# Perceiver block with cross-attention, grouped causal self-attention and gated feed-forward

A Trainium2 kernel in raw Bass, and a series of changes to it. Each change is traced through the code, then its result is given.

The kernel takes 256 tokens through 16-head cross-attention over 4096 context rows, causal self-attention in four key/value groups of four query heads, and a gated feed-forward in four units. The sync engine streams chunks into `f_ring`; the scalar engine writes a high part and the vector engine a low part of each, and `three_pass` on the tensor engine multiplies the parts into PSUM banks. The scalar engine also evacuates banks and runs Exp and Silu, the vector engine does maxima, normalisation and additions, and gpsimd sets constants and copies value slices. Each engine runs its own instruction stream with hardware loops. Only counting semaphores order the streams: an instruction increments one when it completes, and waits compare it with a target that is a constant or computed from the chunk, head, group or unit index.

## The inputs

The reference program's inputs, by name, type and shape:

~~~text
x: float32 [1, 256, 512]
ctx_2048: float32 [1, 4096, 512]
L0_xattn_wq: float32 [512, 512]
L0_xattn_bq: float32 [512]
L0_xattn_wkv: float32 [1024, 512]
L0_xattn_bkv: float32 [1024]
L0_xattn_wp: float32 [512, 512]
L0_xattn_bp: float32 [512]
L0_attn_weight_qkv: float32 [3072, 512]
L0_attn_weight_proj: float32 [512, 2048]
L0_ffn_w_gate_up: float32 [4096, 512]
L0_ffn_w_down: float32 [512, 2048]
~~~

## The kernel

This version passes the check below. Parts that the changes do not touch are left out, as marked.

~~~python
from contextlib import ExitStack
import numpy as np
import concourse.bass as bass
from concourse import mybir
F32 = mybir.dt.float32
F32R = mybir.dt.float32r
BF16 = mybir.dt.bfloat16
ALU = mybir.AluOpType
ACT = mybir.ActivationFunctionType
AX = mybir.AxisListType
P = 128
N = 256
NT = N // P
D = 512
KT = D // P
M = 4096
H = 16
DH = D // H
HPG = P // DH
SPLIT_ROWS = 3 * DH
MAX_ROWS = 2
MT = M // P
CHUNKS = MT // 4
CW = 4 * N
XSCALE = float(DH) ** -0.5
NKV = 4
QPG = 4
HD = 128
SSCALE = float(HD) ** -0.5
MASKED = -3.0e38
MAGIC = 12582912.0
QMAX = 127.0
QMIN_SCALE = 1e-8
EPS = 1e-5
CTX0 = 2
NCTX = M // D
SK = CTX0 + NCTX
SV = SK + 1
SQ0 = SK + 2
FF0 = SQ0 + 2 * NKV
FF_UNITS = 4
NSTREAM = FF0 + 3 * FF_UNITS
class Order:
    def __init__(self, eng, sem):
        self.eng, self.sem, self.base, self.n, self.start = eng, sem, 0, 0, 0
    def step(self, instruction):
        instruction.then_inc(self.sem, 1)
        self.n += 1
        self.eng.wait_ge(self.sem, self.base + self.n)
    def enter(self, done_before, i, steps):
        self.base, self.n, self.steps = done_before + i * steps, 0, steps
    def leave(self, done_before, iterations):
        assert self.n == self.steps, (self.n, self.steps)
        self.base, self.n = done_before + iterations * self.steps, 0
def positive(value):
    return not isinstance(value, int) or value > 0
def wait(eng, sem, value):
    if positive(value):
        eng.wait_ge(sem, value)
def perceiver(nc, x_in, stream, wq_in, wp_in, bias_cols, bias_rows, out):
    with ExitStack() as ctx:
        def sem(name):
            return ctx.enter_context(nc.semaphore(name))
        def sb(name, shape, dt, scope=None):
            return (scope or ctx).enter_context(nc.sbuf_tensor(name, shape, dt))
        kh_dram = nc.dram_tensor("kh_scratch", [D, M], F32, kind="Internal").ap()
        kl_dram = nc.dram_tensor("kl_scratch", [D, M], F32, kind="Internal").ap()
        qh_dram = nc.dram_tensor("qh_scratch", [D, N], F32, kind="Internal").ap()
        ql_dram = nc.dram_tensor("ql_scratch", [D, N], F32, kind="Internal").ap()
# ... lines 70 to 152 left out
        ps = ctx.enter_context(nc.psum_tensor("ps", [P, 8, 512], F32))
        def bank(i):
            return ps[:, i, :]
# ... lines 156 to 193 left out
        def slot(s):
            return s % 2 if s < FF0 else (s - FF0 + 2) % 3
        def uses(s):
            return sum(slot(r) == slot(s) for r in range(s + 1))
        def load(sp, s, which):
            sp.dma_start(f_ring[which][:], stream[s]).then_inc(f_loaded[which], 16)
        def parts(s, which):
            if isinstance(s, int) and s < CTX0:
                return wkv_h[s], wkv_l[s]
            return h_ring[which], l_ring[which]
        def high(act, s, which, loads):
            act.wait_ge(f_loaded[which], 16 * loads)
            nc.scalar.copy(parts(s, which)[0][:], f_ring[which][:]).then_inc(h_ready, 1)
        def low(dve, s, which):
            h, l = parts(s, which)
            dve.wait_ge(h_ready, s + 1)
            nc.vector.tensor_tensor(l[:], f_ring[which][:], h[:].bitcast(F32),
                                    ALU.subtract).then_inc(l_ready, 1)
        def three_pass(out_ap, lh, ll, rh, rl, start, stop):
            nc.tensor.matmul(out_ap, lh, rh, start=start, stop=False)
            nc.tensor.matmul(out_ap, lh, rl, start=False, stop=False)
            return nc.tensor.matmul(out_ap, ll, rh, start=False, stop=stop)
# ... lines 216 to 235 left out
        def quantize_tokens(order, values):
            quantize(order, values[:], amax[:], tok_s[:], tok_inv[:], NT)
            nc.vector.tensor_scalar_max(tok_q[:], values[:], -QMAX).then_inc(quant_ready, 1)
# ... lines 239 to 246 left out
        def _(sp):
# ... lines 248 to 255 left out
            def store_q():
                for g in range(KT):
                    sp.wait_ge(qh_ready, g + 1)
                    sp.dma_start(qh_dram[g * P:(g + 1) * P, :], qh_buf[:, g, :]).then_inc(q_stored, 16)
                    sp.wait_ge(ql_ready, g + 1)
                    sp.dma_start(ql_dram[g * P:(g + 1) * P, :], ql_buf[:, g, :]).then_inc(q_stored, 16)
            def context_chunk(i, k):
                c = 2 * i + k
                sp.wait_ge(l_ready, c + 4)
                load(sp, c + 5, 1 - k)
                if isinstance(i, int) and c == 1:
                    store_q()
                for g in range(KT):
                    sp.wait_ge(kh_evac, 4 * c + g + 1)
                    sp.dma_start(kh_dram[g * P:(g + 1) * P, bass.ts(c, D)],
                                 kh_buf[:, g, :].bitcast(F32)).then_inc(k_stored[g], 16)
                    sp.wait_ge(kl_evac, 4 * c + g + 1)
                    sp.dma_start(kl_dram[g * P:(g + 1) * P, bass.ts(c, D)],
                                 kl_buf[:, g, :].bitcast(F32)).then_inc(k_stored[g], 16)
# ... lines 275 to 282 left out
            def load_q(to, done, h):
                for r, src in enumerate((qh_dram, qh_dram, ql_dram)):
                    sp.dma_start(to[r * DH:(r + 1) * DH, :].bitcast(F32), src[bass.ts(h, DH), :]).then_inc(done, 16)
            def load_k(p, h, quarter):
                at = slice(quarter * M // 4, (quarter + 1) * M // 4)
                for r, src in enumerate((kh_dram, kl_dram, kh_dram)):
                    sp.dma_start(k_stack[p][r * DH:(r + 1) * DH, at].bitcast(F32),
                                 src[bass.ts(h, DH), at]).then_inc(ks_loaded[p][quarter], 16)
            for h in range(2):
                load_q(q_max[h], qm_loaded[h], h)
# ... lines 293 to 309 left out
            load_head_after(H - 3, 1)
            with sp.Fori(0, (FF0 - SK) // 2 - 2) as i:
                for k in range(2):
                    sp.wait_ge(l_ready, 2 * i + SK + 3 + k)
# ... lines 314 to 316 left out
            for s in (FF0 + 1, FF0 + 2):
                sp.wait_ge(l_ready, s - 2)
                load(sp, s, slot(s))
            with sp.Fori(1, FF_UNITS) as u:
                for k, which in enumerate((2, 0, 1)):
                    sp.wait_ge(l_ready, 3 * u + FF0 + k - 2)
                    load(sp, 3 * u + FF0 + k, which)
            for t in range(NT):
                sp.wait_ge(down_added, NT * (FF_UNITS - 1) + t + 1)
                sp.dma_start(out[t * P:(t + 1) * P, :], x_cur[:, t, :]).then_inc(out_stored, 16)
            sp.wait_ge(out_stored, 16 * NT)
        @block.gpsimd
        def _(pool):
            order = Order(pool, pool_order)
            order.step(nc.gpsimd.memset(minus_half[:], -0.5))
            for tile in (ident, ident_b, pick):
                order.step(nc.gpsimd.memset(tile[:], 0.0))
            nc.gpsimd.memset(ones[:], 1.0).then_inc(consts_ready, 1)
            for tile in (ident, ident_b):
                nc.gpsimd.affine_select(out=tile[:], in_=tile[:], compare_op=ALU.not_equal, fill=1.0, base=0,
                                        pattern=[[-1, P]], channel_multiplier=1).then_inc(consts_ready, 1)
            for first in (0, 64):
                order.step(nc.gpsimd.affine_select(out=pick[:], in_=pick[:], compare_op=ALU.not_equal, fill=1.0,
                                                   base=-first, pattern=[[-1, DH + 1]], channel_multiplier=1))
            pool.wait_ge(var_ready, 1)
            nc.gpsimd.tensor_tensor(rstd[:], var_eps[:], minus_half[:], ALU.pow).then_inc(rstd_ready, 1)
            pool.wait_ge(ks_loaded[0][0], 48)
            nc.gpsimd.memset(o_t[:], 0.0).then_inc(ones_set, 1)
            for i in range(2):
                pool.wait_ge(ones_set, 2 * i + 1)
                nc.gpsimd.memset(v_head[i][:, :, DH:DH + 1], 1.0).then_inc(ones_set, 1)
                pool.wait_ge(ones_set, 2 * i + 2)
                nc.gpsimd.memset(k_stack[i][SPLIT_ROWS:P, :].bitcast(F32), 1.0).then_inc(ones_set, 1)
            pool.wait_ge(ones_set, 5)
            def copy_v(h, p):
                wait(pool, pv_done, 8 * h - 8)
                nc.gpsimd.tensor_copy(v_head[p][:, :, 0:DH], v_all[:, h, :, :]).then_inc(vh_ready, 1)
            for h in range(2):
                copy_v(h, h)
            with pool.Fori(1, H // 2) as i:
                copy_v(2 * i, 0)
                copy_v(2 * i + 1, 1)
            pool.wait_ge(o_done, NT * H)
            order.step(nc.gpsimd.memset(mask[:], 0.0))
            nc.gpsimd.affine_select(out=mask[:], in_=mask[:], compare_op=ALU.is_ge, fill=MASKED, base=0,
                                    pattern=[[P, NT], [-1, N]], channel_multiplier=1).then_inc(mask_ready, 1)
            pool.wait_ge(var_ready, 2)
            nc.gpsimd.tensor_tensor(rstd[:], var_eps[:], minus_half[:], ALU.pow).then_inc(rstd_ready, 1)
            pool.wait_ge(linl_ready, 4)
            def copy_group(g):
                wait(pool, av_done, 4 * g)
                nc.gpsimd.tensor_copy(vg_h[:], vs_h[:, :, bass.ts(g, HD)].bitcast(F32)).then_inc(vg_ready, 1)
                nc.gpsimd.tensor_copy(vg_l[:], vs_l[:, :, bass.ts(g, HD)].bitcast(F32)).then_inc(vg_ready, 1)
            copy_group(0)
            with pool.Fori(1, NKV) as g:
                copy_group(g)
            pool.wait_ge(var_ready, 3)
            nc.gpsimd.tensor_tensor(rstd[:], var_eps[:], minus_half[:], ALU.pow).then_inc(rstd_ready, 1)
        @block.scalar
        def _(act):
            act.dma_start(x_cur[:], x_in.rearrange("(t p) d -> p t d", p=P)).then_inc(x_loaded, 16)
            for half in range(2):
                act.dma_start((o_all, w_raw)[half][:], wq_in.rearrange("(o p) i -> p o i", p=P)[
                    :, 2 * half:2 * half + 2, :]).then_inc(w_loaded[half], 16)
            act.dma_start(biases[:], bias_cols).then_inc(rows_loaded, 16)
# ... lines 382 to 385 left out
            def evacuate_transposed(count, banks, to):
                act.wait_ge(tr_done, count)
                for i, b in enumerate(banks):
                    per = KT // len(banks)
                    nc.scalar.copy(to[:, per * i:per * (i + 1), :].rearrange("p k n -> p (k n)"),
                                   bank(b).bitcast(BF16)).then_inc(tr_evac, 1)
            def context_chunk(i, k):
                c = 2 * i + k
                wait(act, k_done, 4 * c)
                high(act, c + 3, 1 - k, i + 2 + k)
                for mt in range(4):
                    act.wait_ge(v_done, 4 * c + mt + 1)
                    nc.scalar.copy(v_all[:, :, 4 * c + mt, :],
                                   bank(2 + mt % 2).rearrange("p (h d) -> p h d", d=DH)).then_inc(v_evac, 1)
                if isinstance(i, int) and c == 0:
                    evacuate_transposed(1, (4,), tok_t)
                    evacuate_transposed(2, (5, 6), wq_t)
                    act.wait_ge(rows_loaded, 48)
                if isinstance(i, int) and c == 1:
                    evacuate_transposed(3, (7, 4), wp_t)
                    act.wait_ge(row_done, 1)
                    nc.scalar.copy(swp_row[:], bank(5)).then_inc(row_evac, 1)
                    act.wait_ge(row_done, 2)
                    nc.scalar.copy(sx_row[:], bank(6)[:, 0:N]).then_inc(row_evac, 1)
                for g in range(KT):
                    act.wait_ge(k_done, 4 * c + g + 1)
                    wait(act, k_stored[g], 32 * c)
                    nc.scalar.activation(kh_buf[:, g, :], bank(g % 2), ACT.Identity,
                                         bias=biases[:, KT + g:KT + g + 1]).then_inc(kh_evac, 1)
            context_chunk(0, 0)
            context_chunk(0, 1)
            with act.Fori(1, NCTX // 2) as i:
                context_chunk(i, 0)
                context_chunk(i, 1)
            act.wait_ge(k_done, KT * NCTX)
            high(act, SV, 1, uses(SV))
            def exponentials(h):
                for c in range(CHUNKS):
                    act.wait_ge(s_done, 8 * h + c + 1)
                    wait(act, pv_done, 8 * h + c - 3)
                    nc.scalar.activation(p_ring[:, c % 4, :], ps[:, 2 * (c % 2):2 * (c % 2) + 2, :].rearrange(
                        "p b n -> p (b n)"), ACT.Exp, scale=XSCALE).then_inc(exp_done, 1)
            exponentials(0)
            with act.Fori(1, H) as h:
                exponentials(h)
            evacuate_transposed(4, (4,), tok_t)
            def normalized_high(nth):
                for u in range(2):
                    act.wait_ge(xt_done, 2 * nth + u + 1)
                    nc.scalar.copy(xt_h[:, 2 * u:2 * u + 2, :].rearrange("p k n -> p (k n)"),
                                   bank(6 + u)).then_inc(xth_ready, 1)
            def flat(ap):
                return ap.rearrange("p a n -> p (a n)")
            normalized_high(0)
            for u in range(2):
                act.wait_ge(lin_done, 1 + u)
                nc.scalar.copy(flat(kt_h[:, 2 * u:2 * u + 2, :]), bank(4 + u)).then_inc(linh_ready, 1)
            high(act, SQ0, 0, uses(SQ0))
            for t in range(NT):
                act.wait_ge(lin_done, 3 + t)
                nc.scalar.copy(vs_h[:, t, :], bank(4 + t)).then_inc(linh_ready, 1)
            high(act, SQ0 + 1, 1, uses(SQ0 + 1))
            for u in range(2):
                act.wait_ge(lin_done, 5 + u)
                nc.scalar.copy(flat(qt_h[:, 2 * u:2 * u + 2, :]), bank(4 + u)).then_inc(linh_ready, 1)
            def group(g, more):
                def exponential(j):
                    act.wait_ge(bias_ready, 4 * g + j + 1)
                    for st in range(NT):
                        nc.scalar.activation(probs[:, j % 2, st, :], probs[:, j % 2, st, :], ACT.Exp,
                                             bias=s_bias[:, j % 2, st:st + 1], scale=SSCALE,
                                             accum_out=s_sum[:, j % 2, st:st + 1]).then_inc(pe_ready, 1)
                def transposed_high(j):
                    act.wait_ge(pt_done, 4 * g + j + 1)
                    if j > 0:
                        act.wait_ge(av_done, 4 * g + j)
                    nc.scalar.copy(flat(pt_h[:]), bank(2)).then_inc(pth_ready, 1)
                def output_high(j):
                    act.wait_ge(av_done, 4 * g + j + 1)
                    nc.scalar.copy(ot_h[:, j, :], bank(3)[:, 0:N]).then_inc(oth_ready, 1)
                def next_query(u):
                    act.wait_ge(lin_done, 2 * g + 7 + u)
                    act.wait_ge(sc_done, 4 * g + 2 * u + 2)
                    nc.scalar.copy(flat(qt_h[:, 2 * u:2 * u + 2, :]), bank(4 + u)).then_inc(linh_ready, 1)
                exponential(0)
                exponential(1)
                if more:
                    next_query(0)
                    act.wait_ge(lin_done, 6)
                    high(act, 2 * g + SQ0 + 2, 0, g + SQ0 // 2 + 2)
                transposed_high(0)
                exponential(2)
                transposed_high(1)
                output_high(0)
                exponential(3)
                transposed_high(2)
                if more:
                    next_query(1)
                output_high(1)
                transposed_high(3)
                output_high(2)
                output_high(3)
                if more:
                    act.wait_ge(lin_done, 2 * g + 8)
                    high(act, 2 * g + SQ0 + 3, 1, g + SQ0 // 2 + 2)
            with act.Fori(0, NKV - 1) as g:
                group(g, True)
            high(act, FF0, 2, uses(FF0))
            act.wait_ge(pp_done, NT * (NKV - 1))
            high(act, FF0 + 1, 0, uses(FF0 + 1))
            group(NKV - 1, False)
            act.wait_ge(pp_done, NT * NKV)
            high(act, FF0 + 2, 1, uses(FF0 + 2))
            normalized_high(1)
            def unit(u, more):
                for v in range(2):
                    act.wait_ge(gu_done, 4 * u + 2 * v + 1)
                    nc.scalar.activation(gate[:, v, :], bank(v), ACT.Silu).then_inc(gate_ready, 1)
                    act.wait_ge(hid_ready, 2 * u + v + 1)
                    nc.scalar.copy(flat(ht_h[:, 2 * v:2 * v + 2, :]), hid[:, v, :]).then_inc(hth_ready, 1)
                    if more:
                        act.wait_ge(gu_done, 4 * u + 2 * v + 2)
                        high(act, 3 * u + FF0 + 3 + v, (2, 0)[v], u + (2, uses(FF0 + 1) + 1)[v])
                if more:
                    act.wait_ge(down_done, 2 * u + 2)
                    high(act, 3 * u + FF0 + 5, 1, u + uses(FF0 + 2) + 1)
            with act.Fori(0, FF_UNITS - 1) as u:
                unit(u, True)
            unit(FF_UNITS - 1, False)
        @block.vector
        def _(dve):
# ... lines 517 to 558 left out
            def context_chunk(i, k):
                c = 2 * i + k
                low(dve, c + 3, 1 - k)
                if isinstance(i, int) and c == 1:
                    for nth in (2, 3):
                        quantize_weight_half(nth, wp_s)
                    weight_and_token_rows()
                    split_queries()
                for g in range(KT):
                    dve.wait_ge(kh_evac, 4 * c + g + 1)
                    nc.vector.scalar_tensor_tensor(out=kl_buf[:, g, :], in0=bank(g % 2),
                                                   scalar=biases[:, KT + g:KT + g + 1],
                                                   in1=kh_buf[:, g, :].bitcast(F32), op0=ALU.add,
                                                   op1=ALU.subtract).then_inc(kl_evac, 1)
# ... lines 573 to 575 left out
            context_chunk(0, 1)
            with dve.Fori(1, NCTX // 2) as i:
                context_chunk(i, 0)
                context_chunk(i, 1)
            order = Order(dve, dve_order_b)
            def chunk_maxima(h, first, last):
                for j in range(first, last):
                    dve.wait_ge(max_done, 16 * h + j + 1)
                    nc.vector.reduce_max(m_part[:, j // NT, j % NT:j % NT + 1], bank(4 + j % 2),
                                         AX.X).then_inc(max_read, 1)
            def minus_maximum(h, p):
                dve.wait_ge(max_read, 16 * h + 16)
                order.step(nc.vector.tensor_reduce(neg_m[:], m_part[:].rearrange("p c t -> p t c"), axis=AX.X,
                                                   op=ALU.max, negate=True))
                order.step(nc.vector.tensor_copy(neg_hl[:, :, 0].bitcast(F32R), neg_m[:]))
                nc.vector.tensor_tensor(neg_hl[:, :, 1], neg_m[:], neg_hl[:, :, 0],
                                        ALU.subtract).then_inc(negm_ready, 1)
                dve.wait_ge(mrow_done, h + 1)
                nc.vector.tensor_copy(q_stack[p][SPLIT_ROWS:SPLIT_ROWS + MAX_ROWS, :],
                                      bank(7)[SPLIT_ROWS:SPLIT_ROWS + MAX_ROWS, 0:N]).then_inc(mrow_ready, 1)
            def evacuate_output(h):
                dve.wait_ge(pv_done, 8 * h + 8)
                for at in (0, 64):
                    nc.vector.tensor_copy(o_t[at:at + DH + 1, :], bank(6)[at:at + DH + 1, 0:N]).then_inc(ot_evac, 1)
            def normalize_output(h):
                dve.wait_ge(merge_done, h + 1)
                order.step(nc.vector.reciprocal(r_den[:], bank(7).rearrange("p (t c) -> p t c", c=64)[:, 0:NT, DH]))
                for t in range(NT):
                    nc.vector.tensor_scalar(o_all[:, t, bass.ts(h, DH)], bank(7)[:, 64 * t:64 * t + DH],
                                            r_den[:, t:t + 1], None, ALU.mult).then_inc(o_done, 1)
            chunk_maxima(0, 0, 16)
            minus_maximum(0, 0)
            low(dve, SV, 1)
            dve.wait_ge(ones_set, 5)
            chunk_maxima(1, 0, 16)
            minus_maximum(1, 1)
            def head(h, p):
                evacuate_output(h - 1)
                chunk_maxima(h + 1, 0, 9)
                normalize_output(h - 1)
                chunk_maxima(h + 1, 9, 16)
                minus_maximum(h + 1, 1 - p)
            with dve.Fori(0, H // 2 - 1) as i:
                order.enter(4, i, 6)
                head(2 * i + 1, 1)
                head(2 * i + 2, 0)
                order.leave(4, H // 2 - 1)
            for h in (H - 2, H - 1):
                evacuate_output(h)
                normalize_output(h)
            dve.wait_ge(o_done, NT * H)
            for t in range(NT):
                order.step(nc.vector.tensor_tensor(o_all[:, t, :], o_all[:, t, :], bv_row[:], ALU.add))
            quantize_tokens(order, o_all)
            for t in range(NT):
                dve.wait_ge(proj_done, t + 1)
                order.step(nc.vector.scalar_tensor_tensor(out=x_hat[:, t, :], in0=bank(t), scalar=tok_s[:, t:t + 1],
                                                          in1=swp_row[:], op0=ALU.mult, op1=ALU.mult))
                order.step(nc.vector.tensor_tensor(x_cur[:, t, :], x_cur[:, t, :], x_hat[:, t, :], ALU.add))
            layer_norm(dve, order, 2).then_inc(xhat_ready, 1)
            def flat(ap):
                return ap.rearrange("p a n -> p (a n)")
            def low_of(to, whole, high_part, done):
                nc.vector.tensor_tensor(to, whole, high_part.bitcast(F32), ALU.subtract).then_inc(done, 1)
            def normalized_low(nth):
                for u in range(2):
                    dve.wait_ge(xth_ready, 2 * nth + u + 1)
                    low_of(flat(xt_l[:, 2 * u:2 * u + 2, :]), bank(6 + u), flat(xt_h[:, 2 * u:2 * u + 2, :]),
                           xtl_ready)
# ... lines 645 to 652 left out
            low(dve, SQ0 + 1, 1)
            for u in range(2):
                dve.wait_ge(linh_ready, 5 + u)
                low_of(flat(qt_l[:, 2 * u:2 * u + 2, :]), bank(4 + u), flat(qt_h[:, 2 * u:2 * u + 2, :]), linl_ready)
            dve.wait_ge(mask_ready, 1)
            order = Order(dve, dve_order_c)
            def group(g, more):
                def mask_and_maximum(j):
                    dve.wait_ge(sc_done, 4 * g + j + 1)
                    if j >= 2:
                        dve.wait_ge(pt_done, 4 * g + j - 1)
                    nc.vector.tensor_tensor(probs[:, j % 2], bank(j % 2).rearrange("p (t n) -> p t n", n=N),
                                            mask[:], ALU.add).then_inc(sc_read, 1)
                    dve.wait_ge(sc_read, 4 * g + j + 1)
                    order.step(nc.vector.tensor_reduce(s_max[:, j % 2, :], probs[:, j % 2], axis=AX.X, op=ALU.max,
                                                       negate=True))
                    nc.vector.tensor_scalar_mul(s_bias[:, j % 2, :], s_max[:, j % 2, :], SSCALE).then_inc(bias_ready, 1)
                def normalize(j):
                    dve.wait_ge(pe_ready, 8 * g + 2 * j + 2)
                    order.step(nc.vector.reciprocal(s_inv[:, j % 2, :], s_sum[:, j % 2, :]))
                    for st in range(NT):
                        ins = nc.vector.tensor_scalar(probs[:, j % 2, st, :], probs[:, j % 2, st, :],
                                                      s_inv[:, j % 2, st:st + 1], None, ALU.mult)
                        ins.then_inc(pn_ready, 1)
                def transposed_low(j):
                    dve.wait_ge(pth_ready, 4 * g + j + 1)
                    low_of(flat(pt_l[:]), bank(2), flat(pt_h[:]), ptl_ready)
                def output_low(j):
                    dve.wait_ge(oth_ready, 4 * g + j + 1)
                    low_of(ot_l[:, j, :], bank(3)[:, 0:N], ot_h[:, j, :], otl_ready)
                def next_query(u):
                    dve.wait_ge(linh_ready, 2 * g + 7 + u)
                    low_of(flat(qt_l[:, 2 * u:2 * u + 2, :]), bank(4 + u), flat(qt_h[:, 2 * u:2 * u + 2, :]),
                           linl_ready)
                mask_and_maximum(0)
                mask_and_maximum(1)
                normalize(0)
                if more:
                    next_query(0)
                mask_and_maximum(2)
                transposed_low(0)
                normalize(1)
                transposed_low(1)
                output_low(0)
                mask_and_maximum(3)
                if more:
                    low(dve, 2 * g + SQ0 + 2, 0)
                normalize(2)
                transposed_low(2)
                if more:
                    next_query(1)
                output_low(1)
                normalize(3)
                transposed_low(3)
                output_low(2)
                output_low(3)
                if more:
                    low(dve, 2 * g + SQ0 + 3, 1)
                for t in range(NT):
                    dve.wait_ge(pp_done, 2 * g + t + 1)
                    nc.vector.tensor_tensor(x_cur[:, t, :], x_cur[:, t, :], bank(6 + t), ALU.add).then_inc(pp_added, 1)
                    dve.wait_ge(pp_added, 2 * g + t + 1)
            with dve.Fori(0, NKV - 1) as g:
                order.enter(0, g, 8)
# ... lines 717 to 725 left out
            def unit(u, more):
                for v in range(2):
                    dve.wait_ge(gate_ready, 2 * u + v + 1)
                    dve.wait_ge(gu_done, 4 * u + 2 * v + 2)
                    nc.vector.tensor_tensor(hid[:, v, :], gate[:, v, :], bank(2 + v), ALU.mult).then_inc(hid_ready, 1)
                    dve.wait_ge(hth_ready, 2 * u + v + 1)
                    low_of(flat(ht_l[:, 2 * v:2 * v + 2, :]), hid[:, v, :], flat(ht_h[:, 2 * v:2 * v + 2, :]),
                           htl_ready)
                    if more:
                        low(dve, 3 * u + FF0 + 3 + v, (2, 0)[v])
                if more:
                    low(dve, 3 * u + FF0 + 5, 1)
                for t in range(NT):
                    dve.wait_ge(down_done, 2 * u + t + 1)
                    nc.vector.tensor_tensor(x_cur[:, t, :], x_cur[:, t, :], bank(4 + t), ALU.add).then_inc(down_added, 1)
                    dve.wait_ge(down_added, 2 * u + t + 1)
            with dve.Fori(0, FF_UNITS - 1) as u:
                unit(u, True)
            unit(FF_UNITS - 1, False)
        @block.tensor
        def _(pe):
            def at128(t):
                return slice(t * P, (t + 1) * P)
            def split_chunk(s):
                pe.wait_ge(h_ready, s + 1)
                pe.wait_ge(l_ready, s + 1)
# ... lines 752 to 758 left out
            def prepare_queries():
                pe.wait_ge(consts_ready, 3)
                pe.wait_ge(quant_ready, 1)
                transpose_tokens().then_inc(tr_done, 1)
                pe.wait_ge(w_used, 2)
                transpose_weights((5, 6)).then_inc(tr_done, 1)
# ... lines 765 to 782 left out
            def context_chunk(i, k):
                c = 2 * i + k
                split_chunk(c + CTX0)
                for mt in range(4):
                    wait(pe, v_evac, 4 * c + mt - 1)
                    for kt in range(KT):
                        last = three_pass(bank(2 + mt % 2), h_ring[k][:, kt, at128(mt)], l_ring[k][:, kt, at128(mt)],
                                          wkv_h[1][:, kt, :], wkv_l[1][:, kt, :], kt == 0, kt == KT - 1)
                    last.then_inc(v_done, 1)
                if isinstance(i, int) and c == 0:
                    prepare_queries()
                if isinstance(i, int) and c == 1:
                    project_queries()
                for g in range(KT):
                    wait(pe, kl_evac, 4 * c + g - 1)
                    for kt in range(KT):
                        last = three_pass(bank(g % 2), wkv_h[0][:, kt, at128(g)], wkv_l[0][:, kt, at128(g)],
                                          h_ring[k][:, kt, :], l_ring[k][:, kt, :], kt == 0, kt == KT - 1)
                    last.then_inc(k_done, 1)
            context_chunk(0, 0)
            context_chunk(0, 1)
            with nc.tensor.Fori(1, NCTX // 2) as i:
                context_chunk(i, 0)
                context_chunk(i, 1)
            def maximum_pass(h, p, loads, first, last):
                for j in range(first, last):
                    mc, t = j // NT, j % NT
                    if j == 0:
                        pe.wait_ge(qm_loaded[p], 48 * loads)
                    if j % 4 == 0:
                        pe.wait_ge(ks_loaded[p][j // 4], 48 * loads)
                    wait(pe, max_read, 16 * h + j - 1)
                    nc.tensor.matmul(bank(4 + j % 2), q_max[p][0:SPLIT_ROWS, at128(t)],
                                     k_stack[p][0:SPLIT_ROWS, mc * D:(mc + 1) * D], start=True,
                                     stop=True).then_inc(max_done, 1)
            def maximum_rows(h):
                pe.wait_ge(negm_ready, h + 1)
                wait(pe, o_done, NT * h - NT)
                for t in range(NT):
                    last = nc.tensor.matmul(bank(7)[SPLIT_ROWS:SPLIT_ROWS + MAX_ROWS, at128(t)], neg_hl[:, t, :],
                                            ident[:], start=True, stop=True)
                last.then_inc(mrow_done, 1)
            def merge(h):
                pe.wait_ge(ot_evac, 2 * h + 2)
                for t in range(NT):
                    last = nc.tensor.matmul(bank(7)[:, 64 * t:64 * t + DH + 1], o_t[0:64 + DH + 1, at128(t)],
                                            pick[0:64 + DH + 1, :], start=True, stop=True)
                last.then_inc(merge_done, 1)
            def scores(h, p, loads, c):
                if c == 0:
                    pe.wait_ge(mrow_ready, h + 1)
                    pe.wait_ge(qs_loaded[p], 48 * loads)
                wait(pe, exp_done, 8 * h + c - 1)
                for k in range(4):
                    last = nc.tensor.matmul(ps[:, 2 * (c % 2) + k // 2, (k % 2) * N:(k % 2 + 1) * N],
                                            k_stack[p][0:SPLIT_ROWS + MAX_ROWS, at128(4 * c + k)],
                                            q_stack[p][0:SPLIT_ROWS + MAX_ROWS, :], start=True, stop=True)
                last.then_inc(s_done, 1)
            def values(h, p, c):
                pe.wait_ge(exp_done, 8 * h + c + 1)
                if c == 0:
                    pe.wait_ge(vh_ready, h + 1)
                    wait(pe, ot_evac, 2 * h)
                for k in range(4):
                    t = 4 * c + k
                    last = nc.tensor.matmul(bank(6)[64 * (k % 2):64 * (k % 2) + DH + 1, 0:N], v_head[p][:, t, :],
                                            p_ring[:, c % 4, k * N:(k + 1) * N], start=t < 2, stop=t >= MT - 2)
                last.then_inc(pv_done, 1)
            MAX_AT = (0, 3, 6, 9, 12, 14, 16, 16, 16)
            def head(h, p, loads, next_loads, merges=True):
                for c in range(CHUNKS):
                    scores(h, p, loads, c)
                    if merges and c == 2:
                        merge(h - 1)
                    if next_loads is not None:
                        maximum_pass(h + 1, 1 - p, next_loads, MAX_AT[c], MAX_AT[c + 1])
                        if c == CHUNKS - 1:
                            maximum_rows(h + 1)
                    if c > 0:
                        values(h, p, c - 1)
                values(h, p, CHUNKS - 1)
            maximum_pass(0, 0, 1, 0, 16)
            maximum_rows(0)
            pe.wait_ge(ones_set, 5)
            head(0, 0, 1, 1, merges=False)
            with nc.tensor.Fori(0, H // 2 - 1) as i:
# ... lines 869 to 890 left out
            def project_to_columns(w, u, to):
                for v in range(2):
                    for kt in range(KT):
                        last = three_pass(to[:, v * N:(v + 1) * N], h_ring[w][:, kt, at128(2 * u + v)],
                                          l_ring[w][:, kt, at128(2 * u + v)], xt_h[:, kt, :], xt_l[:, kt, :],
                                          kt == 0, kt == KT - 1)
                return last
# ... lines 898 to 906 left out
                                      h_ring[1][:, kt, :], l_ring[1][:, kt, :], kt == 0, kt == KT - 1)
                last.then_inc(lin_done, 1)
            split_chunk(SQ0)
            for u in range(2):
                pe.wait_ge(linl_ready, 3 + u)
                project_to_columns(0, u, bank(4 + u)).then_inc(lin_done, 1)
            def group(g, more):
                def scores(j):
                    pe.wait_ge(linl_ready, 2 * g + 5 + j // 2)
                    if j >= 2:
                        pe.wait_ge(sc_read, 4 * g + j - 1)
                    for st in range(NT):
                        last = three_pass(bank(j % 2)[:, st * N:(st + 1) * N], qt_h[:, j, at128(st)],
                                          qt_l[:, j, at128(st)], kt_h[:, g, :], kt_l[:, g, :], True, True)
                    last.then_inc(sc_done, 1)
                def next_query(u):
                    pe.wait_ge(linl_ready, 2 * g + 5 + u)
                    if u == 0:
                        split_chunk(2 * g + SQ0 + 1)
                    project_to_columns(1, u, bank(4 + u)).then_inc(lin_done, 1)
                def transpose_probs(j):
                    pe.wait_ge(pn_ready, 8 * g + 2 * j + 2)
                    if j > 0:
                        pe.wait_ge(ptl_ready, 4 * g + j)
                    for tt in range(NT):
                        for st in range(NT):
                            last = nc.tensor.transpose(bank(2)[:, tt * N + st * P:tt * N + (st + 1) * P],
                                                       probs[:, j % 2, st, at128(tt)], ident[:])
                    last.then_inc(pt_done, 1)
                def values(j):
                    pe.wait_ge(ptl_ready, 4 * g + j + 1)
                    if j > 0:
                        pe.wait_ge(otl_ready, 4 * g + j)
                    if j == 0:
                        pe.wait_ge(vg_ready, 2 * g + 2)
                    for tt in range(NT):
                        last = three_pass(bank(3)[:, 0:N], vg_h[:, tt, :], vg_l[:, tt, :], pt_h[:, tt, :],
                                          pt_l[:, tt, :], tt == 0, tt == NT - 1)
                    last.then_inc(av_done, 1)
                scores(0)
                scores(1)
                if more:
                    next_query(0)
                transpose_probs(0)
                scores(2)
                transpose_probs(1)
                values(0)
                scores(3)
                if more:
                    next_query(1)
                transpose_probs(2)
                values(1)
                transpose_probs(3)
                values(2)
                values(3)
                pe.wait_ge(otl_ready, 4 * g + 4)
                split_chunk(2 * g + SQ0 + 2 if more else FF0 - 1)
                w = 0 if more else 1
                for t in range(NT):
                    for j in range(QPG):
                        last = three_pass(bank(6 + t), ot_h[:, j, at128(t)], ot_l[:, j, at128(t)], h_ring[w][:, j, :],
                                          l_ring[w][:, j, :], j == 0, j == QPG - 1)
                    last.then_inc(pp_done, 1)
            with nc.tensor.Fori(0, NKV - 1) as g:
                group(g, True)
            group(NKV - 1, False)
            transpose_normalized(1)
            def unit(u):
                for v, w in enumerate((2, 0)):
                    split_chunk(3 * u + FF0 + v)
                    for q in range(2):
                        project_to_columns(w, q, bank(2 * q + v)).then_inc(gu_done, 1)
                split_chunk(3 * u + FF0 + 2)
                for half in range(2):
                    pe.wait_ge(htl_ready, 2 * u + half + 1)
                    for t in range(NT):
                        for kt in (2 * half, 2 * half + 1):
                            last = three_pass(bank(4 + t), ht_h[:, kt, at128(t)], ht_l[:, kt, at128(t)],
                                              h_ring[1][:, kt, :], l_ring[1][:, kt, :], kt == 0, kt == KT - 1)
                        if half == 1:
                            last.then_inc(down_done, 1)
            with nc.tensor.Fori(0, FF_UNITS) as u:
                unit(u)
def kernel(**inputs):
    import concourse.bacc as bacc
    from concourse.bass_utils import run_bass_kernel_spmd
    def array(name):
        return np.asarray(inputs[name])
    def packed(weight_t):
        return weight_t.reshape(KT, P, D).transpose(1, 0, 2)
# ... lines 997 to 999 left out
    group_rows = (QPG + 2) * HD
    queries = [packed(qkv[g * group_rows:g * group_rows + QPG * HD].T) for g in range(NKV)]
    projections = [packed(proj_t[g * D:(g + 1) * D]) for g in range(NKV)]
    def of_groups(first):
        return packed(np.concatenate([qkv[g * group_rows + first:g * group_rows + first + HD]
                                      for g in range(NKV)]).T)
    def gate_and_up(w):
        return packed(np.concatenate([gate_up[w * 2 * P:(w + 1) * 2 * P],
                                      gate_up[FF_UNITS * D + w * 2 * P:FF_UNITS * D + (w + 1) * 2 * P]]).T)
    chunks = [packed(wkv[:D].T), packed(wkv[D:].T)]
    chunks += [packed(context_t[:, c * D:(c + 1) * D]) for c in range(NCTX)]
    chunks += [of_groups(QPG * HD), of_groups((QPG + 1) * HD), queries[0], queries[1]]
    for g in range(NKV - 2):
        chunks += [projections[g], queries[g + 2]]
    chunks += projections[NKV - 2:]
    for u in range(FF_UNITS):
        chunks += [gate_and_up(2 * u), gate_and_up(2 * u + 1), packed(down_t[u * D:(u + 1) * D])]
    bkv = array("L0_xattn_bkv")
    arrays = {
# ... lines 1019 to 1023 left out
        "bias_rows": np.tile(np.concatenate([bkv[D:], array("L0_xattn_bp")]), (P, 1)),
# ... lines 1025 to 1027 left out
    args = [nc.dram_tensor(name, a.shape, mybir.dt.from_np(a.dtype), kind="ExternalInput").ap()
            for name, a in arrays.items()]
    out = nc.dram_tensor("out", (N, D), F32, kind="ExternalOutput").ap()
# ... lines 1031 to 1034 left out
~~~

## The check

Each version is built for the chip and then run in the instruction-level simulator with its race detector on. The run must end, and the outputs must be finite and agree with the reference within bounds. A version can fail by a data race (a PSUM bank conflict among them), a semaphore race, a deadlock, NaN or inf, wrong values, a read of memory that it has not written, or a refusal by the build. The simulator fills memory that was never written with NaN and refuses most reads of bytes that still belong to an earlier tile.

## Change 1, to the kernel above

~~~diff
--- before.py
+++ after.py
@@ -935,8 +935,7 @@
                     last.then_inc(pt_done, 1)
                 def values(j):
                     pe.wait_ge(ptl_ready, 4 * g + j + 1)
-                    if j > 0:
-                        pe.wait_ge(otl_ready, 4 * g + j)
+                    wait(pe, otl_ready, 4 * g + j)
                     if j == 0:
                         pe.wait_ge(vg_ready, 2 * g + 2)
                     for tt in range(NT):
@@ -960,6 +959,7 @@
                 values(2)
                 values(3)
                 pe.wait_ge(otl_ready, 4 * g + 4)
+                wait(pe, pp_added, 2 * g)
                 split_chunk(2 * g + SQ0 + 2 if more else FF0 - 1)
                 w = 0 if more else 1
                 for t in range(NT):
~~~

The otl_ready wait in values now also covers j = 0, and the tensor engine waits for pp_added to reach 2 * g before a group's output projection. Two things are to be checked: whether bank(3) and bank(6 + t) are rewritten only after the previous group's reads, and whether otl_ready and pp_added can reach these targets without work that the waiting tensor engine has yet to issue.

`bank(3)` is written by `values(j)` and read by `output_high(j)`, then by `output_low(j)`, which waits for `oth_ready` and adds one to `otl_ready`. A count of 4g means that both reads of all four j in group g - 1 are over, so `values(0)` overwrites a free bank; for j above 0 the target 4g + j covers the reads of j - 1. `bank(6 + t)` is read only by the additions into `x_cur` in these groups, each adding one to `pp_added`. Two additions a group make 2g cover every group before g.

For j = 0 the tensor engine has already executed `pe.wait_ge(otl_ready, 4 * g + 4)` with the previous g, which is the same 4g. The `pp_added` wait stands after `otl_ready` 4g + 4. The vector engine reaches `output_low(3)` of group g only after finishing group g - 1, whose last step waits for `pp_added` 2(g - 1) + 2 = 2g. Those additions need `pp_done` up to 2g, issued in group g - 1. At g = 0 both targets are zero, so no wait depends on later tensor work.

Verdict: it passes the check.

Result: the version passed the check.

## Change 2, to the kernel above

~~~diff
--- before.py
+++ after.py
@@ -472,6 +472,7 @@
                 if more:
                     next_query(0)
                     act.wait_ge(lin_done, 6)
+                    wait(act, pp_done, 2 * g)
                     high(act, 2 * g + SQ0 + 2, 0, g + SQ0 // 2 + 2)
                 transposed_high(0)
                 exponential(2)
@@ -500,8 +501,11 @@
             def unit(u, more):
                 for v in range(2):
                     act.wait_ge(gu_done, 4 * u + 2 * v + 1)
+                    wait(act, hid_ready, 2 * u)
                     nc.scalar.activation(gate[:, v, :], bank(v), ACT.Silu).then_inc(gate_ready, 1)
                     act.wait_ge(hid_ready, 2 * u + v + 1)
+                    if v == 0:
+                        wait(act, down_done, 2 * u)
                     nc.scalar.copy(flat(ht_h[:, 2 * v:2 * v + 2, :]), hid[:, v, :]).then_inc(hth_ready, 1)
                     if more:
                         act.wait_ge(gu_done, 4 * u + 2 * v + 2)
@@ -595,6 +599,7 @@
                                       bank(7)[SPLIT_ROWS:SPLIT_ROWS + MAX_ROWS, 0:N]).then_inc(mrow_ready, 1)
             def evacuate_output(h):
                 dve.wait_ge(pv_done, 8 * h + 8)
+                wait(dve, merge_done, h)
                 for at in (0, 64):
                     nc.vector.tensor_copy(o_t[at:at + DH + 1, :], bank(6)[at:at + DH + 1, 0:N]).then_inc(ot_evac, 1)
             def normalize_output(h):
@@ -974,9 +979,11 @@
             def unit(u):
                 for v, w in enumerate((2, 0)):
                     split_chunk(3 * u + FF0 + v)
+                    wait(pe, hid_ready, 2 * u)
                     for q in range(2):
                         project_to_columns(w, q, bank(2 * q + v)).then_inc(gu_done, 1)
                 split_chunk(3 * u + FF0 + 2)
+                wait(pe, down_added, 2 * u)
                 for half in range(2):
                     pe.wait_ge(htl_ready, 2 * u + half + 1)
                     for t in range(NT):
~~~

Waits on pp_done, hid_ready, down_done, merge_done and down_added are added on the scalar, vector and tensor engines ahead of writes to reused buffers and banks. Two things are to be checked: whether every added target counts only work that can finish before the waiting instruction, and whether o_t, gate, ht_h, h_ring[0] and the feed-forward banks are overwritten only after their last readers.

`merge_done` gains one a head, `pp_done` two a group, and `hid_ready`, `down_done` and `down_added` two a unit, so targets h, 2g and 2u count earlier heads, groups and units only. `normalize_output(h - 1)` has already waited for `merge_done` h. `next_query(0)` waits for `lin_done` 2g + 7, whose matmuls follow the previous projection, and matmuls complete in program order. Scalar unit u - 1 waited for `hid_ready` 2u and `down_done` 2u. Tensor unit u - 1 waited for `htl_ready` 2u, which comes after `hid_ready` 2u. The additions behind `down_added` 2u need `down_done` 2u and a chunk split after it, nothing from unit u.

`o_t` is read by `merge(h - 1)`, `gate` by the `hid` multiply, and `ht_h` by the down matmuls that `down_done` 2u closes; v = 1 follows the v = 0 wait. `h_ring[0]` is freed by `lin_done` 6 at g = 0 and by the projection of group g - 1 afterwards. Banks 0 to 3 are read by Silu and the multiply, both over at `hid_ready` 2u; banks 4 and 5 by the additions. Each overwrite comes last.

Verdict: it passes the check.

Result: the version passed the check.

## Change 3, on top of change 2

~~~diff
--- before.py
+++ after.py
@@ -343,19 +343,16 @@
             pool.wait_ge(ks_loaded[0][0], 48)
             nc.gpsimd.memset(o_t[:], 0.0).then_inc(ones_set, 1)
             for i in range(2):
-                pool.wait_ge(ones_set, 2 * i + 1)
                 nc.gpsimd.memset(v_head[i][:, :, DH:DH + 1], 1.0).then_inc(ones_set, 1)
-                pool.wait_ge(ones_set, 2 * i + 2)
                 nc.gpsimd.memset(k_stack[i][SPLIT_ROWS:P, :].bitcast(F32), 1.0).then_inc(ones_set, 1)
-            pool.wait_ge(ones_set, 5)
             def copy_v(h, p):
                 wait(pool, pv_done, 8 * h - 8)
                 nc.gpsimd.tensor_copy(v_head[p][:, :, 0:DH], v_all[:, h, :, :]).then_inc(vh_ready, 1)
-            for h in range(2):
-                copy_v(h, h)
-            with pool.Fori(1, H // 2) as i:
-                copy_v(2 * i, 0)
+            copy_v(0, 0)
+            with pool.Fori(0, H // 2 - 1) as i:
                 copy_v(2 * i + 1, 1)
+                copy_v(2 * i + 2, 0)
+            copy_v(H - 1, 1)
             pool.wait_ge(o_done, NT * H)
             order.step(nc.gpsimd.memset(mask[:], 0.0))
             nc.gpsimd.affine_select(out=mask[:], in_=mask[:], compare_op=ALU.is_ge, fill=MASKED, base=0,
@@ -363,13 +360,10 @@
             pool.wait_ge(var_ready, 2)
             nc.gpsimd.tensor_tensor(rstd[:], var_eps[:], minus_half[:], ALU.pow).then_inc(rstd_ready, 1)
             pool.wait_ge(linl_ready, 4)
-            def copy_group(g):
-                wait(pool, av_done, 4 * g)
+            with pool.Fori(0, NKV) as g:
+                pool.wait_ge(av_done, 4 * g)
                 nc.gpsimd.tensor_copy(vg_h[:], vs_h[:, :, bass.ts(g, HD)].bitcast(F32)).then_inc(vg_ready, 1)
                 nc.gpsimd.tensor_copy(vg_l[:], vs_l[:, :, bass.ts(g, HD)].bitcast(F32)).then_inc(vg_ready, 1)
-            copy_group(0)
-            with pool.Fori(1, NKV) as g:
-                copy_group(g)
             pool.wait_ge(var_ready, 3)
             nc.gpsimd.tensor_tensor(rstd[:], var_eps[:], minus_half[:], ALU.pow).then_inc(rstd_ready, 1)
         @block.scalar
@@ -457,11 +451,12 @@
                                              accum_out=s_sum[:, j % 2, st:st + 1]).then_inc(pe_ready, 1)
                 def transposed_high(j):
                     act.wait_ge(pt_done, 4 * g + j + 1)
-                    if j > 0:
-                        act.wait_ge(av_done, 4 * g + j)
+                    wait(act, av_done, 4 * g + j)
                     nc.scalar.copy(flat(pt_h[:]), bank(2)).then_inc(pth_ready, 1)
                 def output_high(j):
                     act.wait_ge(av_done, 4 * g + j + 1)
+                    if j == 0:
+                        wait(act, pp_done, 2 * g)
                     nc.scalar.copy(ot_h[:, j, :], bank(3)[:, 0:N]).then_inc(oth_ready, 1)
                 def next_query(u):
                     act.wait_ge(lin_done, 2 * g + 7 + u)
@@ -664,8 +659,7 @@
             def group(g, more):
                 def mask_and_maximum(j):
                     dve.wait_ge(sc_done, 4 * g + j + 1)
-                    if j >= 2:
-                        dve.wait_ge(pt_done, 4 * g + j - 1)
+                    wait(dve, pt_done, 4 * g + max(j - 1, 0))
                     nc.vector.tensor_tensor(probs[:, j % 2], bank(j % 2).rearrange("p (t n) -> p t n", n=N),
                                             mask[:], ALU.add).then_inc(sc_read, 1)
                     dve.wait_ge(sc_read, 4 * g + j + 1)
@@ -918,8 +912,7 @@
             def group(g, more):
                 def scores(j):
                     pe.wait_ge(linl_ready, 2 * g + 5 + j // 2)
-                    if j >= 2:
-                        pe.wait_ge(sc_read, 4 * g + j - 1)
+                    wait(pe, sc_read, 4 * g + max(j - 1, 0))
                     for st in range(NT):
                         last = three_pass(bank(j % 2)[:, st * N:(st + 1) * N], qt_h[:, j, at128(st)],
                                           qt_l[:, j, at128(st)], kt_h[:, g, :], kt_l[:, g, :], True, True)
@@ -931,8 +924,7 @@
                     project_to_columns(1, u, bank(4 + u)).then_inc(lin_done, 1)
                 def transpose_probs(j):
                     pe.wait_ge(pn_ready, 8 * g + 2 * j + 2)
-                    if j > 0:
-                        pe.wait_ge(ptl_ready, 4 * g + j)
+                    wait(pe, ptl_ready, 4 * g + j)
                     for tt in range(NT):
                         for st in range(NT):
                             last = nc.tensor.transpose(bank(2)[:, tt * N + st * P:tt * N + (st + 1) * P],
@@ -940,8 +932,7 @@
                     last.then_inc(pt_done, 1)
                 def values(j):
                     pe.wait_ge(ptl_ready, 4 * g + j + 1)
-                    if j > 0:
-                        pe.wait_ge(otl_ready, 4 * g + j)
+                    wait(pe, otl_ready, 4 * g + j)
                     if j == 0:
                         pe.wait_ge(vg_ready, 2 * g + 2)
                     for tt in range(NT):
@@ -965,6 +956,7 @@
                 values(2)
                 values(3)
                 pe.wait_ge(otl_ready, 4 * g + 4)
+                wait(pe, pp_added, 2 * g)
                 split_chunk(2 * g + SQ0 + 2 if more else FF0 - 1)
                 w = 0 if more else 1
                 for t in range(NT):
~~~

The ones_set waits between the gpsimd memsets go, the copy_v and vg_h/vg_l copy loops are regrouped, and several attention waits are added or made unconditional. Two things are to be checked: whether the o_t, v_head and k_stack memsets need no order among themselves or against copy_v, and whether every copy_v call keeps its head, its v_head half and a sufficient pv_done target.

The memset of `v_head[0][:, :, DH:DH + 1]` covers 128 partitions, and the next instruction, the memset of `k_stack[0][SPLIT_ROWS:P, :]`, covers the 32 partitions from 96, with no wait between. A Q7 core's 16-partition share is counted from an instruction's first partition. Partitions 96 to 111 therefore fall to core 6 in the first memset and to core 0 in the second. The Trainium skill's GPSIMD Engine Reference says consecutive Pool instructions are no barrier between cores: each goes on when its own share is done.

Core 0 can thus write `k_stack[0]` while core 6 still writes `v_head[0]` in the same 16 partitions. The bytes differ, yet two cores writing one partition group together is unsafe. `k_stack[0]` against `v_head[1]`, `v_head[1]` against `k_stack[1]`, and `k_stack[1]` against `copy_v(0, 0)` share the fault but come later in program order.

`copy_v` still takes heads 0, then 2i + 1 and 2i + 2 for seven trips, then 15, odd heads in half 1. Its target 8h - 8 closes head h - 2, the half's last reader. The race is at the memsets.

Verdict: it fails with a data race.

Result: the version failed with a data race.

~~~text
RaceCondition: Serialization hazard (Pool instruction with Q7 core 6 writing SBUF partitions 96-111 then Pool instruction with Q7 core 0 writing SBUF partitions 96-111): the earlier instruction is Pool instruction #17 and engine Pool is only synchronized with Pool instructions through #15 when the current instruction issues; two Q7 cores both reading, or both writing, the same 16 SBUF partitions at the same time can corrupt data and hang the Pool engine (seen on trn2 hardware). Make the Pool engine wait for the earlier instruction's completion before it issues the current one.
Earlier instruction:
I-561 :  PL Memset out=[dt.float32@v_head0_set+32:[[1056, 128], [33, 32]]] mode=Const constant=1065353216  update:S[ones_set]++1
Current instruction:
[cut]
~~~
